# A change to a kernel

A Trainium2 kernel in raw Bass. Each change is traced through the code before it is run; then its result is given, and at the end why.

## The inputs

The reference program's inputs, by name, type and shape:

~~~text
x: float32 [6250, 64]
src: int32 [206250]
dst: int32 [206250]
edge_weight: float32 [206250]
L0_gnn_W1_rel: float32 [64, 64]
L0_gnn_W1_root: float32 [64, 64]
L0_gnn_b1: float32 [64]
L0_gnn_W2_rel: float32 [64, 64]
L0_gnn_W2_root: float32 [64, 64]
L0_gnn_b2: float32 [64]
L1_gnn_Qw0: float32 [64, 64]
L1_gnn_Qb0: float32 [64]
L1_gnn_Ww0: float32 [64, 128]
L1_gnn_Wb0: float32 [64]
L1_gnn_Qw1: float32 [64, 64]
L1_gnn_Qb1: float32 [64]
L1_gnn_Ww1: float32 [64, 128]
L1_gnn_Wb1: float32 [64]
L2_gnn_W1: float32 [64, 64]
L2_gnn_b1: float32 [64]
L2_gnn_W2: float32 [64, 64]
L2_gnn_b2: float32 [64]
L3_gnn_W1: float32 [128, 64]
L3_gnn_b1: float32 [64]
L3_gnn_W2: float32 [64, 64]
L3_gnn_b2: float32 [64]
~~~

## The kernel

This version passes the check below. Parts that the changes do not touch are left out, as marked.

~~~python
import numpy as np
import concourse.bass as bass
from concourse import mybir
from concourse.alu_op_type import AluOpType as ALU
F32, I32, BF16 = mybir.dt.float32, mybir.dt.int32, mybir.dt.bfloat16
ACT = mybir.ActivationFunctionType
AX = mybir.AxisListType
PE_ENGINE, ACT_ENGINE, DVE_ENGINE = (
    mybir.EngineType.PE, mybir.EngineType.Activation, mybir.EngineType.DVE)
P = 128
N_NODES, N_EDGES, D = 6250, 206250, 64
BLOCKS = -(-N_NODES // P)
# ... lines 13 to 15 left out
TILES = -(-(COLS + BLOCKS) // ROUND) * ROUND
ROUNDS = TILES // ROUND
GROUPS = TILES // G
# ... lines 19 to 37 left out
CAP = 64
HALVES = P // CAP
WPB = P // HALVES
NWIN = BLOCKS * WPB
WCH = -(-NWIN // P)
PAIRS = WCH * HALVES
CW = BLOCKS + 1
WG, OCT = 4, 16
FINE = 64
HALF_ROWS = -(-N_EDGES // CAP)
COARSE = -(-(HALF_ROWS + 2) // FINE)
SOON = 6
GROUPS_W = NWIN // WG
# ... lines 51 to 59 stand in the diff
LINE = BLOCKS * P
QUAD = 4
# ... lines 62 to 64 left out
STREAMS, PIECE_SLOTS, W_SLOTS = 7, 10, 4
PIECE_B = 2 * PIECE * QUAD * P
ACT_COUNTS = 4
TPB, RCH = 36, 14
BUCKETS = BLOCKS + 1
# ... lines 70 to 80 left out
FETCH_SETS = 6
TABLE_PARTS = 5
COUNTED = ([g for g in range(QUADS) if g not in (3, 5, 10)], [3, 5, 10])
ROWS_AHEAD, HOT_SETS, MSG_SETS = 12, 4, 4
# ... lines 85 to 90 left out
class Steps:
    def __init__(self, engine, sem):
        self.engine, self.sem, self.n = engine, sem, 0
    def __call__(self, instruction):
        instruction.then_inc(self.sem, 1)
        self.n = self.n + 1
        self.engine.wait_ge(self.sem, self.n)
    def loop(self, begin, end, each, body):
        first = self.n
# ... lines 100 to 105 left out
def build(nc, x_in, src_in, dst_in, w_in, edges_in, halves_in, firsts_in, coarse_in, mats_in, rows_in, qb_in, e2b_in, out):
    from contextlib import ExitStack
    ctx = ExitStack()
    with ctx:
# ... lines 110 to 113 left out
        sem = sems_of(ctx)
# ... lines 115 to 126 left out
        sb = tensors_of(ctx)
# ... lines 128 to 133 left out
        ones_b = sb("ones_b", [P, P], BF16)
# ... lines 135 to 154 left out
        with scope:
            sb = tensors_of(scope)
            coarse = sb("coarse", [P, COARSE], I32)
            fine = sb("fine", [P, PAIRS, FINE], I32)
            below = sb("below", [P, PAIRS, FINE])
            node_no = sb("node_no", [P, PAIRS])
            coarse_row = sb("coarse_row", [P, PAIRS])
            coarse_i = sb("coarse_i", [P, PAIRS], I32)
            iota_s = sb("iota_s", [P, P], BF16)
            before_first = sb("before_first", [P, PAIRS])
            row_of = sb("row_of", [P, PAIRS, 2], I32)
            fetch = sb("fetch", [P, FETCHES, 2, HALVES, 3, CAP], I32)
            mask = sb("mask", [P, HALVES, CAP], I32)
            bits = sb("bits", [P, 2, HALVES, CAP], I32)
# ... lines 169 to 175 stand in the diff
            left_w = sb("left_w", [P, P])
            hot_s = sb("hot_s", [P, HOTS, OCT, P], BF16)
            hot_c = sb("hot_c", [P, HOTS, 4 * OCT, CW], BF16)
# ... lines 179 to 181 left out
            own_loop = sb("own_loop", [P, HALVES, CAP])
            deep = sb("deep", [P, 1])
            totals_w = sb("totals_w", [P, 1 + PAIRS])
# ... lines 185 to 190 stand in the diff
            sb = tensors_of(scope)
            before = sb("before", [P, P])
# ... lines 193 to 209 left out
            place = sb("place", [1, 3, TILES], I32)
# ... lines 211 to 344 left out
        acc = ctx.enter_context(nc.psum_tensor("acc", [P, 8 * BANK], F32))
        spare = acc[:, NBANK * BANK:]
        def bank(k):
            return acc[:, k * BANK:(k + 1) * BANK]
# ... lines 349 to 352 left out
        def mat(name):
            return mats[:, MATS.index(name), :]
        def bias(name, n):
# ... lines 356 to 362 stand in the diff
        fetched = [sem(f"fetched{s}") for s in range(FETCHES)]
# ... lines 364 to 370 stand in the diff
        q_sums, q_biased, q_ready = sem("q_sums"), sem("q_biased"), sem("q_ready")
        dense_sums, dense_out = sem("dense_sums"), sem("dense_out")
# ... lines 373 to 400 left out
        with scope:
            sem = sems_of(scope)
            streamed = [sem(f"streamed{s}") for s in range(STREAMS)]
            act_counted, dve_counted = sem("act_counted"), sem("dve_counted")
            lows_laid = sem("lows_laid")
            counts_made, counts_summed = sem("counts_made"), sem("counts_summed")
# ... lines 407 to 430 left out
        STAGE_NO = {CONV1: 0, CONV2: 1, MEAN1: 2, MEAN2: 3, TO_SRC: 4, EDGE: 5}
        ROOT_NO = {CONV2: 0, MEAN1: 4, MEAN2: 7, BY_SRC: 13, EDGE: 20}
# ... lines 433 to 439 stand in the diff
        def sync_build(sp):
            sp.dma_start(coarse[:, :], coarse_in.partition_broadcast(P)).then_inc(in_firsts, 16)
# ... lines 442 to 446 left out
            sp.dma_start(bi_stack[0:D, :], mats_in[:, MATS.index("bi1"), :]).then_inc(in_weights, 16)
            sp.dma_start(bi_stack[D:2 * D, :], mats_in[:, MATS.index("bi2"), :]).then_inc(in_weights, 16)
            sp.dma_start(e2[0:D, :], mats_in[:, MATS.index("e2"), :]).then_inc(in_weights, 16)
            sp.dma_start(e2[D:ROW, :], e2b_in).then_inc(in_weights, 16)
            for b in range(BLOCKS):
                sp.wait_ge(group_laid, PER_BLOCK * (b + 1))
# ... lines 453 to 456 left out
            sp.sem_inc(build_over, 1)
        def gpsimd_build(pool):
# ... lines 459 to 461 left out
            iota(node_no[:, :], [[P, PAIRS]], 1)
# ... lines 463 to 465 left out
            iota(tile_iota[:, :], [[P, RCH]], 1)
            def fine_lines(b0, b1, which):
                for b in range(b0, b1):
                    pool.indirect_dma_start(
                        fine[:, b, :], None, firsts_in,
                        bass.IndirectOffsetOnAxis(coarse_i[:, b:b + 1], 0)).then_inc(fine_fetched[which], 16)
            pool.wait_ge(coarse_found, 1)
# ... lines 473 to 482 stand in the diff
                    for h in range(HALVES):
                        b = c * HALVES + h
                        pool.indirect_dma_start(
                            fetch[:, c % FETCHES, j, h, :, :].rearrange("p k e -> p (k e)"), None, halves_in,
                            bass.IndirectOffsetOnAxis(row_of[:, b, j:j + 1], 0)
                        ).then_inc(fetched[c % FETCHES], 16)
# ... lines 489 to 491 left out
        def vector_build(dve):
            v = nc.vector
            step = Steps(dve, build_step)
            def coarse_rows():
                step(v.tensor_tensor(below[:, :, 0:COARSE],
                                     coarse[:, None, :].to_broadcast([P, PAIRS, COARSE]),
                                     node_no[:, :].unsqueeze(2).to_broadcast([P, PAIRS, COARSE]), ALU.is_lt))
                step(v.tensor_reduce(coarse_row[:, :], below[:, :, 0:COARSE], AX.X, ALU.add))
                step(v.tensor_scalar(coarse_row[:, :], coarse_row[:, :], -1.0, 0.0, ALU.add, ALU.max))
                v.tensor_copy(coarse_i[:, :], coarse_row[:, :]).then_inc(coarse_found, 1)
# ... lines 502 to 510 stand in the diff
                v.tensor_scalar(row_of[:, of, 1], before_first[:, of], 1.0, None, ALU.max).then_inc(rows_found, 1)
            def shape(c):
                one, two = fetch[:, c % FETCHES, 0], fetch[:, c % FETCHES, 1]
                to = shape_w
                of = node_no[:, c * HALVES:(c + 1) * HALVES].unsqueeze(2).to_broadcast([P, HALVES, CAP])
                dve.wait_ge(fetched[c % FETCHES], 32 * HALVES * (c // FETCHES + 1))
# ... lines 517 to 553 left out
            def hots(o):
                c, at = o // CHUNK_OCTS, o % CHUNK_OCTS * OCT
                low2, column2 = (nums[:, c % 2, k, at:at + OCT, :] for k in range(2))
                parts = parts_w[:, c % 2, at:at + OCT, :, :].rearrange("p a k two -> p (a k) two")
                at_hot = HOT_OF[o % BLOCK_OCTS]
                over = last_on(HOT_OF, o)
                if over is not None:
                    dve.wait_ge(group_built, (over + 1) * PER_OCT)
                ones_of = hot_c[:, at_hot, 0:OCT, :]
                products = hot_c[:, at_hot, OCT:, :]
                v.tensor_tensor(paired(ones_of), ramp(iota_c[:, :], CW), spread(column2, CW), ALU.is_equal)\
# ... lines 565 to 567 left out
                dve.wait_ge(columns_made, o + 1)
                v.tensor_tensor(products.rearrange("p (a k) n -> p a k n", k=3),
# ... lines 570 to 580 stand in the diff
            v.tensor_copy(iota_s[:, :], row_iota[:, :])
            v.tensor_copy(iota_c[:, :], row_iota[:, 0:CW])
            v.memset(ones[:, :], 1.0)
            v.memset(ones_b[:, :], 1.0)
# ... lines 585 to 590 left out
            v.engine_nop().then_inc(consts, 1)
            fine_rows(0, SOON, 0)
# ... lines 593 to 609 stand in the diff
                    split(c + 1)
# ... lines 611 to 618 stand in the diff
                                 AX.X, ALU.add))
            step(v.tensor_reduce(bad[both, 1:2], block_most[both, :], AX.X, ALU.max))
            dve.wait_ge(wrongs_total, 1)
            step(v.tensor_tensor(diagonal, diagonal, bank(6)[both, 1:1 + BLOCKS], ALU.subtract))
            v.tensor_reduce(bad[both, 3:4], bank(6)[both, 1:1 + PAIRS], AX.X, ALU.max)
            step(v.tensor_reduce(bad[both, 2:3], pair_counts[both, :], AX.X, ALU.max))
# ... lines 625 to 634 left out
        def scalar_build(act):
            def lay(c):
# ... lines 637 to 641 left out
                nc.scalar.copy(weight_w[:, c % 2, :], of[:, 2, :]).then_inc(chunk_laid, 1)
            lay(0)
            for g in range(GROUPS_W):
# ... lines 645 to 649 left out
                of = acc[:, at_set * 2 * BANK:(at_set + 1) * 2 * BANK]\
                    .rearrange("p (h n) -> p h n", n=BANK)[:, :, 0:WG * 2 * CW]\
                    .rearrange("p h (t m k) -> p h m k t", t=WG, m=2)
                for m, line in enumerate((a_line, w_line)):
                    to = line[:, b % 2, :].rearrange("p (k h n) -> p h k n", n=WPB, h=HALVES)
                    ins = nc.scalar.copy(to[:, :, :, i * WG:(i + 1) * WG], of[:, :, m, 0:BLOCKS, :])
                ins.then_inc(group_laid, 1)
                c, k = divmod(g, PER_CHUNK)
                if k == 16 and c + 1 < WCH:
# ... lines 659 to 667 stand in the diff
                pe.wait_ge(chunk_shaped, c + 1)
                if not isinstance(c, int) or c >= 1:
                    pe.wait_ge(chunk_laid, c)
                for h in range(HALVES):
                    rows_of, nodes = slice(h * CAP, (h + 1) * CAP), slice(h * WPB, (h + 1) * WPB)
                    for k in range(3):
                        for j in range(HALVES):
                            at = k * P + j * WPB
                            last = mm(bank(6)[rows_of, at:at + WPB], shape_w[:, k, j, :], ident[:, nodes],
# ... lines 677 to 689 stand in the diff
                first = isinstance(b, int) and b == 0
                for g in range(BLOCK_GROUPS):
# ... lines 692 to 695 left out
                    over = last_on(SET_OF, g + (0 if first else BLOCK_GROUPS))
                    if over is not None:
                        pe.wait_ge(group_laid, b * BLOCK_GROUPS + over + 1 - (0 if first else BLOCK_GROUPS))
                    for k in range(WG):
                        at, j = HOT_OF[o], g % PER_OCT * WG + k
                        slots_of = [slice(h * CAP, (h + 1) * CAP) for h in range(HALVES)]
                        to = [bank(SET_OF[g] * 2 + h)[:, k * 2 * CW:(k + 1) * 2 * CW] for h in range(HALVES)]
# ... lines 703 to 705 left out
                        for part in (1, 2):
                            for h, rows_of in enumerate(slots_of):
                                last = mm(to[h][:, CW:], hot_s[rows_of, at, j, :], hot_c[rows_of, at, OCT + 3 * j + part, :],
                                          start=False, stop=True, skip_group_check=True)
                    last.then_inc(group_built, 1)
# ... lines 711 to 717 left out
                turn(c + 1)
            with pe.Fori(0, 2) as h:
                build_block(h + (2 * WCH - 3))
            pe.wait_ge(wrongs_summed, 1)
            mm(bank(6)[:, 0:1 + PAIRS], ones[:, :], totals_w[:, :], start=True, stop=True).then_inc(wrongs_total, 1)
            pe.wait_ge(wrongs_summed, 2)
            mm(bank(6)[:, 64:65], ones[:, :], bad[:, 0:1], start=True, stop=True).then_inc(wrongs_total, 1)
        def root(dve, n):
            nc.vector.engine_nop().then_inc(root_in, 1)
            dve.wait_ge(root_out, n + 1)
# ... lines 728 to 780 left out
        def tensor_turn(pe, layer, c, source, banks=2):
# ... lines 782 to 785 left out
            for t in range(chunk_blocks(c)[1]):
                last = nc.tensor.matmul(bank(n % banks)[0:width, t * P:(t + 1) * P],
                                        source[:, t * width:(t + 1) * width], ident[:, :], start=True, stop=True)
            last.then_inc(turned, 1)
# ... lines 790 to 797 left out
        def tensor_dense(pe, layer, c):
# ... lines 799 to 806 left out
            for t in range(chunk_blocks(c)[1]):
# ... lines 808 to 810 left out
                if layer in (0, 1, 5):
                    k = 0 if layer == 5 else MATS.index(("c1_rel", "c2_rel")[layer])
                    both = (edge_w if layer == 5 else mats)[:, k:k + 2, :]
                    last = mm(bank(4 + n % 2)[:, tile], own, both.rearrange("p a f -> p (a f)"),
# ... lines 815 to 822 left out
                last = mm(right, *pairs_of[1], start=True, stop=True)
            last.then_inc(dense_sums, 1)
        def scalar_turn(act, layer, c, banks=2):
# ... lines 826 to 831 left out
            nc.scalar.copy(xT[0:width, n % 3, 0:cols], bank(n % banks)[0:width, 0:cols]).then_inc(turned_out, 1)
# ... lines 833 to 846 left out
        def load_low(sp, first):
            with sp.Fori(0, ROUNDS) as i:
                for s in range(SLOTS):
                    sp.wait_ge(group_used, first + i * SLOTS + s + 1)
# ... lines 851 to 860 left out
        def gather(pool, table, first):
            with pool.Fori(0, ROUNDS) as i:
                for s in range(SLOTS):
                    pool.wait_ge(idx_staged, first + i * SLOTS + s + 1)
# ... lines 865 to 871 left out
        def scalar_edge(act, first):
            def edge_indices(n, at):
                act.wait_ge(group_used, first + n + 1)
                nc.scalar.copy(idx_ring[:, at % SLOTS, 0:G], gidx[:, bass.ds(n * G, G)])\
                    .then_inc(idx_staged, 1)
            def edge_round(i, last):
                at, of = i * ROUND, {}
                def copy_q(t):
# ... lines 880 to 886 left out
                    nc.scalar.copy(q_now[:, t % 4, :], r[:, bass.ds(of[s][t % G], D)]).then_inc(q_copied, 1)
# ... lines 888 to 907 left out
        def vector_edge(dve, first, loads):
            v = nc.vector
            def edge_hots(i, s, k):
                if k == 0:
                    dve.wait_ge(group_used, first + i * SLOTS + s + 1)
# ... lines 913 to 962 left out
        def tensor_edge(pe, first, gathers):
            mm = nc.tensor.matmul
            with pe.Fori(0, ROUNDS) as i:
                at = i * ROUND
                for t in range(ROUND + 2):
                    s, g = divmod(t, G)
                    if t < ROUND:
                        if g == 0:
                            pe.wait_ge(hot_ready, first + i * SLOTS + s + 1)
# ... lines 972 to 1057 left out
        def gpsimd_general(pool):
# ... lines 1059 to 1072 left out
            first = STAGE_NO[TO_SRC] * GROUPS
            with pool.Fori(0, ROUNDS) as i:
                for s in range(SLOTS):
                    pool.wait_ge(idx_staged, first + i * SLOTS + s + 1)
# ... lines 1077 to 1084 left out
        def scalar_general(act):
# ... lines 1086 to 1116 left out
            for c in range(TCH):
# ... lines 1118 to 1120 left out
                nc.scalar.copy(low_turn[:, c % SLOTS, :], bank(c % 4)[:, 0:P]).then_inc(low_copied, 1)
# ... lines 1122 to 1139 left out
            def send_rows(i, waits):
                for s in range(SLOTS):
# ... lines 1142 to 1147 left out
                    nc.scalar.copy(idx_ring[:, s, 0:G], pos[:, bass.ds(at, G)]).then_inc(idx_staged, 1)
# ... lines 1149 to 1158 left out
        def vector_general(dve):
# ... lines 1160 to 1170 left out
            def dense(layer, c0=0, c1=CHUNKS):
                mid = layer in (2, 3)
                for c in range(c0, c1 + 1):
                    if mid and c < c1:
                        vector_q(dve, layer, c)
                    if c > c0:
                        b0, n = chunk_blocks(c - 1)
# ... lines 1178 to 1393 left out
        def tensor_general(pe):
# ... lines 1395 to 1402 left out
            def dense(layer, source, c0, c1):
# ... lines 1404 to 1410 left out
                for c in range(c0, c1 + lag):
                    if c < c1:
                        b0, n = chunk_blocks(c)
# ... lines 1414 to 1441 left out
            def convolve(edge_pass, layer):
# ... lines 1443 to 1448 left out
                with pe.Fori(0, ROUNDS) as i:
                    for s in range(SLOTS):
# ... lines 1451 to 1455 left out
                        for t in range(G):
# ... lines 1457 to 1459 left out
                            last = mm(acc[:, bass.ds(to[t], columns)], hot[:, s, t, :],
                                      ring[:, s, t, 0:columns],
                                      start=False, stop=True, skip_group_check=True)
                        last.then_inc(group_used, 1)
# ... lines 1464 to 1478 left out
            with pe.Fori(0, ROUNDS) as i:
                for s in range(SLOTS):
# ... lines 1481 to 1483 left out
                    for t in range(G):
                        last = mm(bank(s)[:, t * D:(t + 1) * D], hotT[:, s, t * P:(t + 1) * P],
                                  y[:, bass.ds(of[t], D)], start=True, stop=True)
                    last.then_inc(group_used, 1)
            pe.wait_ge(idx_staged, (STAGE_NO[TO_SRC] + 1) * GROUPS)
            pe.wait_ge(map_loaded, 48)
            convolve(BY_SRC, 5)
# ... lines 1491 to 1496 stand in the diff
        QUAD_OF = [-(-PER_BANK * (k + 1) // QUAD) - 1 for k in range(NBANK)]
        PART_OF = {g: k for k, g in enumerate(QUAD_OF)}
# ... lines 1499 to 1502 left out
        def step_of(p, k, what):
            to = (LAST_TO if k == NBANK - 1 else STEPS_TO)[p][what]
            return None if to is None else (RUN.index(p) * QUADS + QUAD_OF[k] + 1) * PIECES + to
# ... lines 1506 to 1510 left out
        def conv2_step(b):
            return (QUADS + b * QUADS // BLOCKS) * PIECES + b * QUADS * PIECES // BLOCKS % PIECES
# ... lines 1513 to 1547 left out
        def sync_dense(sp):
            a_rows = a_d.rearrange("b p n -> (b p) n")
            def load_counts(i):
                g, j = divmod(i % (QUADS * PIECES), PIECES)
                if i >= STREAMS:
                    m = i - STREAMS
# ... lines 1554 to 1558 left out
                sp.dma_start(pieces[:, i % STREAMS, 0:nb, :],
                             a_d[g * QUAD:g * QUAD + nb, :, j * PIECE * P:(j + 1) * PIECE * P]
                             .rearrange("t p n -> p t n")).then_inc(streamed[i % STREAMS], 16)
            def store_target_rows(c):
                sp.wait_ge(recs_shaped, c + 1)
# ... lines 1564 to 1570 stand in the diff
            sp.wait_ge(w2_cleared, 1)
            for h in range(2):
                half_of = slice(h * D, (h + 1) * D)
                sp.dma_start(w2_pair[half_of, half_of], mats_in[:, MATS.index("e2"), :]).then_inc(w2_here, 16)
            for i in range(STREAMS, MEAN_FROM * PIECES):
                load_counts(i)
                if i in ROWS_AT:
                    store_target_rows(ROWS_AT[i])
            for i in sorted(ROWS_AT):
                if i >= MEAN_FROM * PIECES:
                    store_target_rows(ROWS_AT[i])
# ... lines 1582 to 1589 left out
            for n in range(2 * QUADS):
                g = n % QUADS
                nb = quad_blocks(g)
                for j in range(PIECES):
# ... lines 1594 to 1596 left out
                    else:
                        sp.wait_ge(piece_used, min(MEAN_FROM * PIECES - STREAMS + 2 * i + 2, MEAN_FROM * PIECES))
                    if i == W_SLOTS - 1:
                        sp.wait_ge(recs_turned, RCH)
                        for half in range(2):
                            sp.wait_ge(rows_kept[half], 16 * -(-(RCH - half) // 2))
# ... lines 1603 to 1681 left out
        def scalar_dense(act):
# ... lines 1683 to 1697 left out
            def count_sources(n, j):
                i = n * PIECES + j
                act.wait_ge(streamed[i % STREAMS], 16 * (i // STREAMS + 1))
# ... lines 1701 to 1710 left out
            def lay_lows(n):
# ... lines 1712 to 1715 left out
                nc.scalar.copy(lows_t(n)[:, 0:cols], bank(1)[:, 0:cols]).then_inc(lows_laid, 1)
            def lay_sums(n):
# ... lines 1718 to 1721 left out
                nc.scalar.copy(sums_t(n)[:, 0:cols], bank(6 + n % 2)[:, 0:cols]).then_inc(sums_laid, 1)
# ... lines 1723 to 1726 left out
            def pair_records(i):
                if i >= 2:
                    act.wait_ge(ranked, i - 1)
                nc.scalar.copy(rec_pairs(i),
                               recs[:, :, SORTED[i] * TPB:(SORTED[i] + 1) * TPB].unsqueeze(3)
                               .to_broadcast([P, 3, TPB, 2]))\
                    .then_inc(pairs_made, 1)
            def keep_base(i):
                act.wait_ge(base_summed, i + 1)
                if i >= 2:
                    act.wait_ge(ranked, i - 1)
                nc.scalar.copy(base_s(i), bank(3)[:, 0:BUCKETS].unsqueeze(2).to_broadcast([P, BUCKETS, 2]))\
                    .then_inc(base_kept, 1)
            def keep_slots(i):
# ... lines 1741 to 1745 left out
                nc.scalar.copy(grid_b(i), of).then_inc(slots_kept, 1)
            def lay_grid(i):
                act.wait_ge(grid_turned, i + 1)
                if i >= 2:
                    act.wait_ge(grid_stored[i % 2], 32 * (i // 2))
                nc.scalar.copy(grid_t(i)[0:2 * BUCKETS, :], bank(3)[0:2 * BUCKETS, 2 * P:3 * P]).then_inc(grid_laid, 1)
            def part_steps(step):
# ... lines 1753 to 1756 left out
                    p, k, half = TURN_AT[step]
                    scalar_turn(act, LAYER[p], 2 * k + half, banks=1)
# ... lines 1759 to 1778 stand in the diff
            for n in range(MEAN_FROM):
                for j in range(PIECES):
# ... lines 1781 to 1784 left out
                    for b in range(BLOCKS):
                        if conv2_step(b) == step:
                            early_sorts(b)
                lay_lows(n)
            act.wait_ge(recs_laid, RCH)
# ... lines 1790 to 1845 left out
        def vector_dense(dve):
            v = nc.vector
            node = Steps(dve, dve_node_step)
            def table_chunk(layer, c):
                b0, nb = chunk_blocks(c)
# ... lines 1851 to 1953 left out
            def count_sources(n, j):
                i, nb = n * PIECES + j, quad_blocks(n % QUADS)
                s = slice(j * PIECE + ACT_COUNTS, (j + 1) * PIECE)
                dve.wait_ge(streamed[i % STREAMS], 16 * (i // STREAMS + 1))
                v.tensor_reduce(cells_of(n)[:, s],
                                pieces[:, i % STREAMS, 0:nb, ACT_COUNTS * P:]
                                .rearrange("p t (s n) -> p s t n", n=P), AX.XY, ALU.add).then_inc(dve_counted, 1)
# ... lines 1961 to 2020 left out
            def mark(i):
                h = marks[:, i % 2, :]
                if i >= 2:
                    dve.wait_ge(ranked, i - 1)
                node(v.tensor_tensor(along(h.rearrange("p (n k) -> p n k", k=TPB)), each(iota_c2[:, :, :], TPB),
                                     by_tile(i), ALU.is_equal))
                v.tensor_tensor_scan(runs[:, i % 2, :], h, h, 0.0, ALU.add, ALU.max).then_inc(marked, 1)
# ... lines 2028 to 2040 left out
            def rank_slots(i):
                h, run = (t[:, i % 2, :].rearrange("p (n k) -> p n k", k=TPB) for t in (marks, runs))
                dve.wait_ge(base_kept, i + 1)
                dve.wait_ge(marked, i + 1)
                node(v.tensor_tensor(along(run), along(run), each(base_s(i), TPB), ALU.add))
                node(v.tensor_tensor(run, run, h, ALU.mult))
                node(v.tensor_tensor(run[:, 0:BUCKETS // 2, :], run[:, 0:BUCKETS // 2, :], run[:, BUCKETS // 2:, :],
                                     ALU.add))
                node(v.tensor_reduce(rank_b[:, :], run[:, 0:BUCKETS // 2, :].rearrange("p n k -> p k n"), AX.X, ALU.add))
                node(v.tensor_copy(rank2[:, :, :], rank_b[:, :].unsqueeze(2).to_broadcast([P, TPB, 2])))
                if i >= 1:
                    dve.wait_ge(placed, i)
                dve.wait_ge(pairs_made, i + 1)
                of = [along(fields[:, :, f, :]) for f in range(2)]
                pair = [each(rec_pairs(i)[:, k], BUCKETS) for k in range(3)]
                v.tensor_tensor(of[0], ramp(iota_c[:, :], TPB), pair[0], ALU.is_equal).then_inc(hot_fields, 1)
                dve.wait_ge(hot_fields, 2 * i + 1)
                v.tensor_tensor(of[1], of[0], pair[2], ALU.mult).then_inc(hot_fields, 1)
                dve.wait_ge(hot_fields, 2 * i + 2)
                v.tensor_tensor(of[0], of[0], pair[1], ALU.mult)
                v.tensor_tensor(along(rank_hot), ramp(iota1_b[:, :], TPB), each(rank2[:, :, :], P), ALU.is_equal)\
                    .then_inc(ranked, 1)
# ... lines 2063 to 2073 left out
            node(v.tensor_copy(d_totals[:, 0:PAIRS], bank(2)[:, 0:PAIRS]))
# ... lines 2075 to 2083 left out
                    part_q(*Q_AT[step])
                if step in DENSE_AT:
                    part_table(*DENSE_AT[step])
# ... lines 2087 to 2097 stand in the diff
                    edge_tiles()
                for j in range(PIECES):
# ... lines 2100 to 2105 left out
                    for b in range(BLOCKS):
                        if conv2_step(b) == step:
# ... lines 2108 to 2112 left out
            dve.wait_ge(recs_laid, RCH)
# ... lines 2114 to 2180 left out
            def take_edges(b):
                dve.wait_ge(group_summed, LAST_GROUP[b] + 1)
                v.tensor_reduce(sums_d[:, b % (2 * PER_BANK), 0:D],
                                bank(4 + b % 2)[:, 0:X3].rearrange("p (k f) -> p f k", k=3),
                                AX.X, ALU.add).then_inc(edge_block_taken, 1)
# ... lines 2186 to 2231 left out
        def tensor_dense_path(pe):
# ... lines 2233 to 2253 left out
            mm(bank(2)[:, 0:PAIRS], ones[:, :], d_counts[:, :], start=True, stop=True).then_inc(counts_summed, 1)
# ... lines 2255 to 2273 left out
            def sum_base(i):
                pe.wait_ge(marked, i + 1)
                if i >= 1:
                    pe.wait_ge(grid_laid, i)
                pe.wait_ge(recs_laid, 4 + i if i < EARLY_SORTS else RCH)
                to_here = runs[:, i % 2, TPB - 1::TPB]
                mm(bank(3)[:, 0:BUCKETS], before_b[:, :], to_here, start=True, stop=False, skip_group_check=True)
                mm(bank(3)[:, 1:BUCKETS], upto_b[:, :], to_here[:, 0:BUCKETS - 1], start=False, stop=True,
                   skip_group_check=True).then_inc(base_summed, 1)
            def place(i):
                pe.wait_ge(ranked, i + 1)
                pe.wait_ge(base_kept, i + 1)
                pe.wait_ge(recs_laid, 6 if i == 1 else 4)
                for k in range(TPB):
                    last = mm(bank(3)[:, P:P + 2 * BUCKETS], rank_hot[:, k, :],
                              fields[:, k, :, :].rearrange("p f n -> p (f n)"), start=k == 0, stop=k == TPB - 1,
                              skip_group_check=True)
                last.then_inc(placed, 1)
            def turn_grid(i):
                pe.wait_ge(slots_kept, i + 1)
                pe.wait_ge(recs_laid, 6 if i == 1 else 5)
                mm(bank(3)[0:2 * BUCKETS, 2 * P:3 * P], grid_b(i), ident_b[:, :], start=True, stop=True)\
                    .then_inc(grid_turned, 1)
            def turn_sums(n):
                pe.wait_ge(sums_laid, n + 1)
                for t in range(quad_blocks(n % QUADS)):
                    last = mm(bank(6 + n % 2)[:, t * D:(t + 1) * D], sums_t(n)[:, t * P:(t + 1) * P], ident2[:, :],
                              start=True, stop=True)
                last.then_inc(sums_turned, 1)
# ... lines 2303 to 2315 left out
            def sum_counts(n, j, piece, table):
# ... lines 2317 to 2326 left out
                for d in range(PIECE):
                    s = j * PIECE + d
                    half = slice(s % 2 * D, (s % 2 + 1) * D)
                    last = mm(bank(1)[half, 0:nb * P], table[:, s, 2 * D:], piece[:, 0:nb, d * P:(d + 1) * P],
# ... lines 2331 to 2344 stand in the diff
                    if n == 0:
                        for c in range(0 if j == 0 else 2 * j + 4, CHUNKS + 1 if j == PIECES - 1 else 2 * j + 6):
# ... lines 2347 to 2349 left out
                    pe.wait_ge(streamed[i % STREAMS], 16 * (i // STREAMS + 1))
                    sum_counts(n, j, pieces[:, i % STREAMS, :, :], x3(n // QUADS))
# ... lines 2352 to 2354 left out
                    for late in (False, True):
                        for b in range(BLOCKS):
                            if conv2_step(b) == i:
                                early_sorts(b, late)
            for n in range(MEAN_FROM, BACK_FROM):
# ... lines 2360 to 2364 left out
                for j in range(PIECES):
# ... lines 2366 to 2368 left out
                    for d in range(PIECE):
                        s = j * PIECE + d
                        half = slice(s % 2 * D, (s % 2 + 1) * D)
                        last = mm(bank(6 + n % 2)[half, 0:nb * P], table[:, s * D:(s + 1) * D],
                                  w_pieces[:, i % W_SLOTS, 0:nb, d * P:(d + 1) * P],
                                  start=s < 2, stop=s >= BLOCKS - 2)
                    last.then_inc(piece_used, 1)
# ... lines 2376 to 2401 left out
            def first_layer(m):
# ... lines 2403 to 2414 left out
                for part in range(3):
                    for h in range(2):
                        last = mm(z[h][:, 0:side * P], tgt3[:, b, part * D:(part + 1) * D], tgt[h],
# ... lines 2418 to 2422 left out
                for j in range(side):
                    for part in range(3):
                        of = slice(part * D, (part + 1) * D)
                        for h in range(2):
                            u = h * side + j
                            to = z[h][:, j * P:(j + 1) * P]
                            if b not in GATHERED:
                                src = t + u if t + u < BLOCKS else b
                                last = mm(to, x3(5)[:, src, of], slot[:, u, 0, :], start=False, stop=part == 2,
                                          skip_group_check=True)
                            elif u < real_tiles(m):
                                last = mm(to, fetched3[:, a % FETCH_SETS, u, of], ident_b[:, :], start=False,
                                          stop=part == 2, skip_group_check=True)
                last.then_inc(edge_sums, 1)
            def second_layer(m):
# ... lines 2438 to 2441 left out
                mm(bank(2 + m % 2)[:, 0:nt * D], ones_b[0:3, :], b2_parts[0:3, 0:nt * D], start=True, stop=False,
                   skip_group_check=True)
                for j in range(nt // 2):
                    last = mm(bank(2 + m % 2)[:, j * P:(j + 1) * P], h_e[:, m % 2, j * P:(j + 1) * P],
                              w2_pair[:, :], start=False, stop=True, skip_group_check=True)
                last.then_inc(msg_sums, 1)
            def add_messages(m):
# ... lines 2449 to 2454 left out
                for j in range(side):
                    for h in range(2):
                        last = mm(bank(4 + b % 2)[:, 0:X3], tgt_hot[:, m % HOT_SETS, h * side + j, :],
# ... lines 2458 to 2460 left out
                                  skip_group_check=True)
                last.then_inc(group_summed, 1)
# ... lines 2463 to 2469 left out
        block = ctx.enter_context(nc.Block())
        @block.sync
# ... lines 2472 to 2477 stand in the diff
        @block.gpsimd
# ... lines 2479 to 2484 stand in the diff
        @block.scalar
# ... lines 2486 to 2491 stand in the diff
        @block.vector
# ... lines 2493 to 2498 stand in the diff
        @block.tensor
# ... lines 2500 to 2505 stand in the diff
_ORDER = ["x_in", "src_in", "dst_in", "w_in", "edges_in", "halves_in", "firsts_in", "coarse_in", "mats_in", "rows_in", "qb_in", "e2b_in"]
def kernel(**inputs):
# ... lines 2508 to 2552 left out
~~~

## The check

Each version is built for the chip and then run in the instruction-level simulator with its race detector on. The run must end, and the outputs must be finite and agree with the reference within bounds. A version can fail by a data race, a semaphore race, a deadlock, NaN or inf, wrong values, a read of memory that it has not written, or a refusal by the build. The simulator fills memory that was never written with NaN and refuses most reads of bytes that still belong to an earlier tile.

## Change 1, to the kernel above

~~~diff
--- before.py
+++ after.py
@@ -51,9 +51,9 @@
 OCTS, PER_OCT = NWIN // OCT, OCT // WG
 CHUNK_OCTS = P // OCT
 PER_CHUNK, PER_BLOCK = P // WG, WPB // WG
-HOTS, PSETS, FETCHES = 3, 3, 3
+HOTS, PSETS, FETCHES = 4, 3, 3
 BLOCK_OCTS, BLOCK_GROUPS = 4, 16
-HOT_OF = (0, 1, 2, 1)
+HOT_OF = (0, 1, 2, 3)
 SET_OF = tuple(g % 3 for g in range(BLOCK_GROUPS - 1)) + (1,)
 WRONGS = WCH * P * P - N_EDGES
 X3 = 3 * D
@@ -169,7 +169,6 @@
             wrong = sb("wrong", [P, HALVES, CAP])
             own_w = sb("own_w", [P, HALVES, CAP])
             shape_w = sb("shape_w", [P, 3, HALVES, CAP])
-            count_copy = sb("count_copy", [P, 2, OCT // 2 * CW])
             nums = sb("nums", [P, 2, 2, P, 2], BF16)
             parts_w = sb("parts_w", [P, 2, P, 3, 2], BF16)
             weight_w = sb("weight_w", [P, 2, P])
@@ -185,6 +184,10 @@
             block_most = sb("block_most", [P, BLOCKS])
             bad = sb("bad", [P, 4])
         pair_counts = below[:, :, :].rearrange("p a b -> p (a b)")[:, 0:BLOCKS * CW]
+        FINE_ROWS = (0, SOON, 17, 28, 39, PAIRS)
+        FINE_AT = {5: 1, 9: 2, 12: 3, 16: 4}
+        below_fine = below[:, :, :].rearrange("p a b -> p (a b)")[:, BLOCKS * CW:BLOCKS * CW + 11 * FINE]\
+            .rearrange("p (a b) -> p a b", b=FINE)
         loops = totals_w[:, 1:]
         scope = ExitStack()
         with scope:
@@ -356,7 +359,7 @@
             i = ROWS.index(name)
             return rows[:, i:i + 1, :].to_broadcast([P, n, D])
         in_firsts, in_nodes, in_weights = sem("in_firsts"), sem("in_nodes"), sem("in_weights")
-        coarse_found, fine_fetched = sem("coarse_found"), [sem(f"fine_fetched{s}") for s in range(2)]
+        coarse_found, fine_fetched = sem("coarse_found"), [sem(f"fine_fetched{s}") for s in range(5)]
         iotas, consts, build_step = sem("iotas"), sem("consts"), sem("build_step")
         rows_found, chunk_shaped, chunk_turned, chunk_laid = (
             sem("rows_found"), sem("chunk_shaped"), sem("chunk_turned"), sem("chunk_laid"))
@@ -364,7 +367,7 @@
         columns_made, hots_made, group_built, group_laid = (
             sem("columns_made"), sem("hots_made"), sem("group_built"), sem("group_laid"))
         line_stored = [sem(f"line_stored{s}") for s in range(2)]
-        block_counted, counts_copied, counts_kept = sem("block_counted"), sem("counts_copied"), sem("counts_kept")
+        block_counted, counts_copied = sem("block_counted"), sem("counts_copied")
         wrongs_summed, wrongs_total, flags_known, build_over = (
             sem("wrongs_summed"), sem("wrongs_total"), sem("flags_known"), sem("build_over"))
         nodes_ready, turned, turned_out = sem("nodes_ready"), sem("turned"), sem("turned_out")
@@ -433,7 +436,6 @@
         DEGREE_ROOT = 3
         TABLE_OF = {0: 0, 1: 1, 2: 0, 3: 1, 5: 0}
         def irregular(engine, yes=True):
-            engine.wait_ge(build_over, 1)
             engine.wait_ge(flags_known, 1)
             k = 0 if yes else 1
             return engine.If(engine.value_load(flags[0:1, k:k + 1], min_val=0, max_val=1) > 0)
@@ -473,10 +475,9 @@
             fine_lines(0, SOON, 0)
             for c in range(WCH):
                 if c == SOON // HALVES:
-                    fine_lines(SOON, PAIRS, 1)
-                    pool.wait_ge(rows_found, 2)
-                elif c == 0:
-                    pool.wait_ge(rows_found, 1)
+                    for which in range(1, len(FINE_ROWS) - 1):
+                        fine_lines(FINE_ROWS[which], FINE_ROWS[which + 1], which)
+                pool.wait_ge(rows_found, sum(HALVES * (c + 1) > first for first in FINE_ROWS[:-1]))
                 if c >= FETCHES:
                     pool.wait_ge(chunk_turned, c - FETCHES + 1)
                 for j in range(2):
@@ -502,9 +503,9 @@
             def fine_rows(b0, b1, which):
                 of = slice(b0, b1)
                 dve.wait_ge(fine_fetched[which], 16 * (b1 - b0))
-                step(v.tensor_tensor(below[:, of, :], fine[:, of, :],
+                step(v.tensor_tensor(below_fine[:, 0:b1 - b0, :], fine[:, of, :],
                                      node_no[:, of].unsqueeze(2).to_broadcast([P, b1 - b0, FINE]), ALU.is_lt))
-                step(v.tensor_reduce(before_first[:, of], below[:, of, :], AX.X, ALU.add))
+                step(v.tensor_reduce(before_first[:, of], below_fine[:, 0:b1 - b0, :], AX.X, ALU.add))
                 step(v.scalar_tensor_tensor(before_first[:, of], coarse_row[:, of], float(FINE), before_first[:, of],
                                             ALU.mult, ALU.add))
                 v.tensor_scalar(row_of[:, of, 0], before_first[:, of], -1.0, 0.0, ALU.add, ALU.max)
@@ -570,11 +571,6 @@
                                 ones_of.unsqueeze(2).to_broadcast([P, OCT, 3, CW]),
                                 parts.unsqueeze(2).to_broadcast([P, 3 * OCT, CW // 2, 2]), ALU.mult)\
                     .then_inc(hots_made, 1)
-            def keep_counts(b):
-                dve.wait_ge(counts_copied, b + 1)
-                v.tensor_reduce(pair_counts[0:32, b * CW:(b + 1) * CW],
-                                count_copy[0:32, b % 2, :].rearrange("p (a n) -> p n a", n=CW),
-                                AX.X, ALU.add).then_inc(counts_kept, 1)
             dve.wait_ge(in_firsts, 16)
             dve.wait_ge(iotas, 5)
             coarse_rows()
@@ -593,17 +589,14 @@
             dve.wait_ge(in_weights, 16 * 7)
             v.tensor_tensor(edge_w[:, 0, :], mat("e1a"), mat("e1b"), ALU.subtract)
             step(v.tensor_copy(edge_w[:, 1, :], mat("e1b")))
+            step(v.memset(pair_counts, 0.0))
             shape(0)
             split(0)
             for o in range(OCTS):
                 c, k = divmod(o, CHUNK_OCTS)
                 hots(o)
-                if o == 1:
-                    fine_rows(SOON, PAIRS, 1)
-                if o == 2:
-                    step(v.memset(pair_counts, 0.0))
-                if o % 4 == 2 and o >= 6:
-                    keep_counts(o // 4 - 1)
+                if o in FINE_AT:
+                    fine_rows(FINE_ROWS[FINE_AT[o]], FINE_ROWS[FINE_AT[o] + 1], FINE_AT[o])
                 if k == 1 and c + 1 < WCH:
                     shape(c + 1)
                 if k == 6 and c + 1 < WCH:
@@ -611,8 +604,7 @@
             v.tensor_reduce(totals_w[:, 0:1], wrongs[:, :], AX.X, ALU.add)
             step(v.tensor_scalar(loops, loops, deep[:, :], None, ALU.mult))
             v.engine_nop().then_inc(wrongs_summed, 1)
-            keep_counts(BLOCKS - 1)
-            dve.wait_ge(counts_kept, BLOCKS)
+            dve.wait_ge(counts_copied, BLOCKS)
             both = slice(0, 64)
             diagonal = pair_counts[both, 0:BLOCKS * CW:CW + 1]
             step(v.tensor_reduce(block_most[both, :], pair_counts[both, :].rearrange("p (b n) -> p b n", n=CW),
@@ -659,9 +651,7 @@
                     lay(c + 1)
                 if i == PER_OCT * (BLOCK_OCTS - 1):
                     act.wait_ge(block_counted, b + 1)
-                    if b >= 2:
-                        act.wait_ge(counts_kept, b - 1)
-                    nc.scalar.copy(count_copy[0:32, b % 2, :], bank(7)[0:32, 0:OCT // 2 * CW]).then_inc(counts_copied, 1)
+                    nc.scalar.copy(pair_counts[0:32, b * CW:(b + 1) * CW], bank(7)[0:32, 0:CW]).then_inc(counts_copied, 1)
         def tensor_build(pe):
             mm = nc.tensor.matmul
             def turn(c):
@@ -677,13 +667,11 @@
                                       start=True, stop=True)
                 last.then_inc(chunk_turned, 1)
             def count_pairs(b, o):
-                half_oct = OCT // 2
                 if o == 0 and (not isinstance(b, int) or b >= 1):
                     pe.wait_ge(counts_copied, b)
-                for h in range(2):
-                    of = hot_c[:, HOT_OF[o], h * half_oct:(h + 1) * half_oct, :].rearrange("p a n -> p (a n)")
-                    last = mm(bank(7)[0:32, 0:half_oct * CW], ones_b[:, 0:32], of, start=o == 0 and h == 0, stop=True,
-                              skip_group_check=True)
+                for k in range(OCT):
+                    last = mm(bank(7)[0:32, 0:CW], ones_b[:, 0:32], hot_c[:, HOT_OF[o], k, :], start=o == 0 and k == 0,
+                              stop=True, skip_group_check=True)
                 if o == BLOCK_OCTS - 1:
                     last.then_inc(block_counted, 1)
             def build_block(b):
@@ -1491,6 +1479,7 @@
             tensor_edge(pe, EDGE * GROUPS, GATHER_NO[EDGE] * ROUNDS)
         ROOT_OF = {CONV2: 0, MEAN1: 8, MEAN2: 15, BY_SRC: 29, EDGE: 36}
         DEGREES = 6
+        PAIRS_AT, MARK_AT, BASE_AT, RANK_AT, PLACE_AT, GRID_AT = (15, 22), (14, 18), (17, 21), (18, 22), (20, 24), (21, 25)
         LAYER = {CONV1: 1, CONV2: 2, MEAN1: 3, MEAN2: 4, BY_SRC: 5}
         RUN = (CONV1, CONV2, MEAN1, MEAN2, BY_SRC)
         MEAN_FROM, BACK_FROM, RUN_QUADS = 2 * QUADS, 4 * QUADS, 5 * QUADS
@@ -1564,7 +1553,7 @@
                 with nc.allow_non_contiguous_dma(reason="one row a tile"):
                     sp.dma_start(tgt_rows_d[c * P:(c + 1) * P, :], rec_fields[:, c % 2, 2, :])\
                         .then_inc(rows_kept[c % 2], 16)
-            ROWS_AT = {conv2_step(5 + 3 * c) + STREAMS + 2: c for c in range(RCH)}
+            ROWS_AT = {conv2_step(5 + 3 * c) + STREAMS + 5: c for c in range(RCH)}
             for i in range(STREAMS):
                 load_counts(i)
             sp.dma_start(b2_rows[:, :], e2b_in.rearrange("a f -> (a f)").partition_broadcast(3)).then_inc(b2_here, 16)
@@ -1759,20 +1748,18 @@
                 if step in Q_AT:
                     part_q(*Q_AT[step])
             def early_sorts(b):
-                if b == 18:
+                if b == PLACE_AT[0]:
                     keep_slots(0)
-                if b % 3 == 0 and 6 <= b < 6 + 3 * RCH:
+                if b % 3 == 2 and 8 <= b < 8 + 3 * RCH:
                     lay_recs(b // 3 - 2)
-                if b in (13, 20):
+                if b in PAIRS_AT:
                     act.wait_ge(recs_laid, 1)
-                    pair_records(b // 20)
-                if b == 23:
-                    lay_grid(1)
-                if b == 19:
-                    lay_grid(0)
-                if b in (15, 19):
-                    keep_base(b // 19)
-                if b == 22:
+                    pair_records(PAIRS_AT.index(b))
+                if b in GRID_AT:
+                    lay_grid(GRID_AT.index(b))
+                if b in BASE_AT:
+                    keep_base(BASE_AT.index(b))
+                if b == PLACE_AT[1]:
                     keep_slots(1)
             for c in range(CHUNKS):
                 scalar_turn(act, 0, c, banks=1)
@@ -2087,11 +2074,11 @@
             def early_sorts(b):
                 if b % 3 == 2 and 5 <= b < 5 + 3 * RCH:
                     tile_records(b // 3 - 1)
-                if b in (14, 18):
+                if b in MARK_AT:
                     dve.wait_ge(recs_laid, 1)
-                    mark(b // 18)
-                if b in (16, 20):
-                    rank_slots(b // 20)
+                    mark(MARK_AT.index(b))
+                if b in RANK_AT:
+                    rank_slots(RANK_AT.index(b))
             for n in range(MEAN_FROM):
                 if n == QUADS:
                     sum_cells(first_cells, 0, deg[:, :])
@@ -2331,14 +2318,14 @@
                               start=s < 2, stop=s >= BLOCKS - 2)
                 last.then_inc(piece_used, 1)
             def early_sorts(b, late):
-                if not late and b in (18, 22):
-                    place(b // 22)
-                if not late and b in (19, 23):
-                    turn_grid(b // 23)
-                if late and b % 3 == 0 and 6 <= b < 6 + 3 * RCH:
+                if not late and b in PLACE_AT:
+                    place(PLACE_AT.index(b))
+                if not late and b in GRID_AT:
+                    turn_grid(GRID_AT.index(b))
+                if late and b % 3 == 2 and 8 <= b < 8 + 3 * RCH:
                     turn_records(b // 3 - 2)
-                if late and b in (15, 19):
-                    sum_base(b // 19)
+                if late and b in BASE_AT:
+                    sum_base(BASE_AT.index(b))
             for n in range(MEAN_FROM):
                 for j in range(PIECES):
                     i = n * PIECES + j
@@ -2472,6 +2459,7 @@
         def _(sp):
             sync_build(sp)
             with irregular(sp):
+                sp.wait_ge(build_over, 1)
                 sync_general(sp)
             with irregular(sp, yes=False):
                 sync_dense(sp)
@@ -2479,6 +2467,7 @@
         def _(pool):
             gpsimd_build(pool)
             with irregular(pool):
+                pool.wait_ge(build_over, 1)
                 gpsimd_general(pool)
             with irregular(pool, yes=False):
                 gpsimd_dense(pool)
@@ -2486,6 +2475,7 @@
         def _(act):
             scalar_build(act)
             with irregular(act):
+                act.wait_ge(build_over, 1)
                 scalar_general(act)
             with irregular(act, yes=False):
                 scalar_dense(act)
@@ -2493,6 +2483,7 @@
         def _(dve):
             vector_build(dve)
             with irregular(dve):
+                dve.wait_ge(build_over, 1)
                 vector_general(dve)
             with irregular(dve, yes=False):
                 vector_dense(dve)
@@ -2500,6 +2491,7 @@
         def _(pe):
             tensor_build(pe)
             with irregular(pe):
+                pe.wait_ge(build_over, 1)
                 tensor_general(pe)
             with irregular(pe, yes=False):
                 tensor_dense_path(pe)
~~~

### Trace

1. The diff, in order.
   - HOTS goes from 3 to 4, and HOT_OF becomes (0,1,2,3).
   - `count_copy` is dropped.
   - `FINE_ROWS`, `FINE_AT` and `below_fine`, a view of `below`, are added.
   - `fine_fetched` has 5 semaphores; `counts_kept` is dropped.
   - `irregular` loses its `build_over` wait.
   - gpsimd issues the fine rows in four later parts, with a new `rows_found` threshold per chunk.
   - `fine_rows` works in `below_fine`.
   - `keep_counts` goes, and the memset of `pair_counts` moves ahead of the loop.
   - ACT copies bank 7, 50 columns, straight into `pair_counts`.
   - PE sums 16 matmuls an oct into bank 7.
   - The sort steps move in the ACT, DVE and PE code; ROWS_AT moves by 3.
   - The five irregular branches gain the `build_over` wait; the regular ones have none.

2. Sizes. BLOCKS = ceil(6250/128) = 49, CW = 50, NWIN = 49*64 = 3136, WCH = 25, PAIRS = 50. `below` has 50*64 = 3200 words. `pair_counts` takes words 0..2449. `below_fine` takes 2450..3153, and 11*64 = 704 words fit. FINE_ROWS is (0,6,17,28,39,50), so the parts are 6, 11, 11, 11, 11; none exceeds 11. COARSE = ceil(3225/64) = 51, within 64.

3. Does the zeroing of `pair_counts` destroy live data? The coarse comparison is reduced through `step` before the memset. The fine comparison now lies above word 2450. The memset is itself a `step`, ahead of `hots(0)`. ACT's first write needs `block_counted`, hence PE, hence `hots_made`, hence the memset. Rows 32..63 keep zeros and are written before `both` reads them. Closed.

4. Can the fine rows deadlock? Pool issues chunks 0, 1 and 2 with threshold 1; at c=3 it issues all four fine parts before waiting. Thresholds are 1 for c=0..2, 2 for c=3..7, 3 for c=8..13, 4 for c=14..18, 5 from c=19. DVE computes parts 1..4 after octs 5, 9, 12 and 16. `shape(1)` comes at oct 1, `shape(2)` at 9, and `shape(3)` at 17, after all five parts. Part 1 waits for 11*16 = 176 on its own semaphore, and its 11 DMAs precede any new pool wait. Each part has its own semaphore and only full counts are awaited, so no increment of another part can meet it. `below_fine` is reused behind `step`. No cycle.

5. Counts. For each oct, k runs 0..15 over `hot_c[:, HOT_OF[o], k, :]`, the ones part. `start` is set only at o=0, k=0. The Trainium skill's PSUM page says later matmuls without that flag add where the bit is set, so 64 products sum in 50 columns. The old code summed 8 columns sets in DVE; the sum is the same. ACT waits `block_counted` b+1, copies fp32 from partitions 0..31, and PE waits `counts_copied` b before its next start. The final DVE read waits for 49. This replaces `keep_counts` completely.

6. Hot slots. With four slots, a slot's previous user is oct o-4, and `hots` waits `(over + 1) * PER_OCT` through `last_on`. Growth is 4096 bytes for `hot_s` and 64*50*2 = 6400 for `hot_c`, less 3200 for `count_copy`: 7296 bytes. The total cannot be formed from the printed lines.

7. Records. `tile_records` runs at b=5,8,...,44. `turn_records` and `lay_recs` now run at b=8,11,...,47, all 14, and 47 is below 49. Are the literal `recs_laid` thresholds still right?
   - `sum_base(0)`, b=17 late: turned 4, waits 4.
   - `place(0)`, b=20 early: turned 4, waits 4.
   - `turn_grid(0)`, b=21: turned 5, waits 5.
   - `sum_base(1)`, b=21 late: turned 5, waits 5; it also waits `grid_laid` 1, from ACT's `lay_grid(0)`, ahead of its `keep_base(1)`.
   - `place(1)`, b=24: turned 6, waits 6.
   - `turn_grid(1)`, b=25: 6 and 6.
   Every bank 3 reader is waited for; the bank conflict suspicion closes here.

8. DVE at b=18 does `mark(1)`, then `rank_slots(0)`, which needs `base_kept` 1 (ACT b=17) and `pairs_made` 1 (ACT b=15). Marks use index 1 against 0. At b=22, `rank_slots(1)` needs `placed` 1 (PE b=20), `base_kept` 2 (b=21) and `pairs_made` 2 (ACT b=22, with no `ranked` wait at i=1). ACT's `keep_slots(0)` at b=20 precedes its `lay_recs(4)`, matching PE's place before turn. No cycle.

9. ROWS_AT. PIECES is not printed; `s = j * PIECE + d` over the 49 blocks in PE suggests 7, giving conv2_step(5)=100 and conv2_step(11)=111. The store of record 0 follows load 112, which depends on about piece 105. DVE reuses `rec_fields[0]` at b=11, step 111, so the store does not need step 111. For c=11 (b=38, step 161) the store follows load 173, needing piece 166, before step 172. c=13 falls at 184, past 182, and is taken by the loop after the loads. This fits, given that PIECES.

10. `build_over` is the delicate part. SP increments it itself after its waits, so SP's `load_counts` of `a_d` still follows the stores in SP's own program. On the other engines nothing but `flags_known` guards the start of dense work. What does that chain cover? DVE waits `counts_copied` 49 and `wrongs_total`, so PE has finished its build matmuls, and ACT has finished group 12 of block 48. Groups 13, 14 and 15 use sets 1, 2 and 1, banks 2 to 5, and ACT may still be reading them.

11. PE's first dense turn on this path uses `banks=1`, hence bank 0, which belongs to set 0; group 12 was its last user and ACT copied it before the counts. Bank 1 likewise. Dense sums in banks 4 and 5 need turned data that ACT copies after its build groups. The `bank(2)` use for `d_counts` comes behind count data that ACT shares in making; its exact waits are left out. The banks hold on what is printed.

12. SBUF: `a_line` and `w_line` of the last block may still be read by the stores while DVE, ACT or pool writes dense tensors. Whether a dense tensor written before any SP-dependent wait overlies those lines depends on allocations left out. The printed lines show no overlap, yet they do not exclude one. The pieces themselves are safe, being written by SP.

13. Weighing. Counts, view bounds, fine-row protocol and sort thresholds agree number by number, which leaves no certain fault. The riskiest access is early dense work beside the last line stores and ACT's last groups. The bank side is closed by `dve.wait_ge(counts_copied, BLOCKS)` and ACT's queue order; the SBUF side is open only in unseen allocations. A pass is forecast, with a data race there as the main alternative.

Verdict before the run: it passes the check (chance of passing: 66 in 100).

### Result

The version failed with a data race.

~~~text
PsumBankConflict: PSUM bank conflict (core 0): PE WRITE(acc) and the earlier Activation READ(acc) both use PSUM bank 2, partitions 0-31, and nothing orders them: the earlier instruction is Activation instruction #1667 and engine PE is only synchronized with Activation instructions through #1663.
Prior Instruction I-8758 : ACT TensorCopy out=[dt.float32@w_line_set+60:[[12544, 128], [64, 2], [128, 49], [1, 4]]] in=[dt.float32@acc_set+1074:[[4096, 128], [512, 2], [1, 49], [100, 4]]]  update:S[group_laid]++1
Current Instruction I-30526 :  PE Matmult wait:S[counts_made]>=1 out=[dt.float32@acc_set+1024:[[4096, 128], [1, 50]]] in=[dt.float32@d_counts_set:[[50, 128], [1, 50]], dt.float32@ones_set:[[128, 128], [1, 128]]] start_tensor_calc=True stop_tensor_calc=True tile_size=(128, 128) tile_position=(0, 0)  update:S[counts_summed]++1
~~~

## Trying a fix

The message pairs PE's `d_counts` matmul into acc_set+1024, bank 2, with Activation's copy from acc_set+1074, the weight columns of bank 2. That copy writes w_line at +60, so i*WG = 60 and i = 15: the last group of a block, set 1 by `SET_OF`. Group 15 makes PE wait for group 13, set 1's previous user. Two copies a group place group 13's end at #1663 and group 15's at #1667, as reported. Step 10 named this exposure, but step 11 dismissed it: `counts_copied` comes at group 12, and `counts_made` adds no later ACT edge. Dropping `build_over` from `irregular` removed the order. PE must wait for all GROUPS_W groups; at its regular branch's start, this covers banks 2 to 5 without the line stores.

~~~diff
--- before.py
+++ after.py
@@ -2495,4 +2495,5 @@
                 tensor_general(pe)
             with irregular(pe, yes=False):
+                pe.wait_ge(group_laid, GROUPS_W)
                 tensor_dense_path(pe)
 _ORDER = ["x_in", "src_in", "dst_in", "w_in", "edges_in", "halves_in", "firsts_in", "coarse_in", "mats_in", "rows_in", "qb_in", "e2b_in"]
~~~

The count is 784 = 16*49, the same last count of `group_laid` that SP awaits, and ACT's remaining groups need nothing from dense PE work, so no cycle arises. All ACT reads of the build's banks then precede PE's dense writes, and DVE's read of bank 2 follows through `counts_summed`. The remaining risk is a hidden SBUF overlap with the last line stores, which the left-out allocations decide; that keeps the chance moderate. Chance of passing: 72 in 100.

The patched version passed the check.

The run confirms that ordering PE behind all 784 groups removes the conflict and that no second fault shows in the check; a chip was not used. The patch cures the fault and keeps the change's other parts. It gives up overlap: PE's dense work in bank 0 also waits for ACT's last groups. A wait directly before the `d_counts` matmul is another possible place; it was not run, and lines 2233 to 2253, just before that matmul, are left out. The forecast's order for DVE's bank 2 read rests on a left-out wait.

## Why change 1 failed

The deciding rule is in the message and in the Trainium skill's PSUM page: TensorE writes and ScalarE reads of one bank and quadrant must be kept apart. Before the change, SP raised `build_over` only after its last `sp.wait_ge(group_laid, PER_BLOCK * (b + 1))`, and PE waited for it. On a chip an overlap raises `PSUM_COLLISION` and can corrupt the read; whether these two overlap in time there is not run.

The trace in hindsight. Step 10 found the gap, but its list is one group too long: PE's own group 15 waits for group 13, so only the reads of groups 14 and 15 could still be open to PE. Step 11 closed it with "comes behind count data that ACT shares in making", assumed with no wait to support it. Step 13 then claimed that `dve.wait_ge(counts_copied, BLOCKS)` closes the banks, against step 10's own finding that it reaches only group 12.

The printed code gave the test: name a wait by which PE learns of group 15. The chain through `flags_known` prints none, while `mm(bank(2)[:, 0:PAIRS], ones[:, :], d_counts[:, :]` reuses the bank. ACT's queue order orders ACT's own copies and does not hold back PE.

Step 12 left an SBUF worry about line stores open. The patched version adds no wait for those stores and passed the check. The sizes in step 2 recount correctly.

To carry over. When a phase-end wait is removed from an engine's path, list the last accesses it covered and, for each PSUM bank and quadrant that the next phase reads or writes, name the wait, or the chain of waits, by which the engine learns that the other engines' accesses there have finished. A count raised before the last groups does not by itself cover them.
